# A change to a kernel

A Trainium2 kernel in raw Bass. Each change is traced through the code before it is run; then its result is given, and at the end why.

## The inputs

From the reference program:

~~~python
kernel_name = 'mk_perceiver_d1_seqx_r4_0f7a23'
~~~

The reference program's inputs, by name, type and shape:

~~~text
x: float32 [8, 64, 256]
ctx_1024: float32 [8, 1601, 256]
mask_BxSxS2_bf0: bool [8, 64, 1601]
L0_xattn_Wq: float32 [256, 256]
L0_xattn_bq: float32 [256]
L0_xattn_Wk: float32 [256, 256]
L0_xattn_bk: float32 [256]
L0_xattn_Wv: float32 [256, 256]
L0_xattn_bv: float32 [256]
L0_xattn_Wo: float32 [256, 256]
L0_xattn_bo: float32 [256]
L0_attn_Wq: float32 [16, 16, 256]
L0_attn_bq: float32 [16, 16]
L0_attn_Wk: float32 [16, 16, 256]
L0_attn_bk: float32 [16, 16]
L0_attn_Wv: float32 [16, 16, 256]
L0_attn_bv: float32 [16, 16]
L0_attn_Wo: float32 [256, 256]
L0_attn_bo: float32 [256]
L0_ffn_W_r: float32 [256, 256]
L0_ffn_W_k: float32 [256, 256]
L0_ffn_W_v: float32 [256, 256]
L0_ffn_mu_r: float32 [256]
L0_ffn_mu_k: float32 [256]
~~~

## The kernel

This version passes the check below. Parts that the changes do not touch are left out, as marked.

~~~python
import concourse.bass as bass
from concourse import mybir
from contextlib import ExitStack
# ... lines 4 to 9 stand in the diff
AX = mybir.AxisListType
P = 128
C_ID, C_PAIR, C_HEAD, C_SIDE = 0, 128, 160, 168
CONSTS = 176
class Ring:
    def __init__(self, banks, filled, freed, per_batch=0):
        self.banks, self.filled, self.freed = banks, filled, freed
        self.n, self.turns = len(banks), per_batch // len(banks)
    def bank(self, u):
        return self.banks[u % self.n]
    def count(self, u, batch):
        return batch * self.turns + u // self.n if self.turns else u // self.n
    def wait_free(self, eng, u, batch=0):
        if u >= self.n:
            eng.wait_ge(self.freed[u % self.n], self.count(u, batch))
    def wait_filled(self, eng, u, batch=0):
        eng.wait_ge(self.filled[u % self.n], self.count(u, batch) + 1)
    def last_fills(self, us):
        last = {}
        for u in us:
            last[u % self.n] = u
        return [(n, u // self.n + 1) for n, u in last.items()]
    def wait_taken(self, eng, us, batch=0):
        for n, count in self.last_fills(us):
            eng.wait_ge(self.freed[n], batch * self.turns + count if self.turns else count)
# ... lines 35 to 37 left out
):
    B, LQ, D = x.shape
    LK = ctx.shape[1]
    H = 16
    DK = D // H
    DH = D // P
    G = H // 2
    PAIR = 2 * DK
    KT = -(-LK // P)
    KTAIL = LK - (KT - 1) * P
    KPAD = KT * P
    CH = 402
    NCH = 4
    KS = NCH * CH
    T = B * LQ
    TJ = T // P
    LAST = B - 1
    QSCALE = -1.0 / DK ** 0.5
# ... lines 56 to 61 stand in the diff
    NK = DH * NCH
    SIDE = [
        [("V", 0), ("V", 1), ("V", 2)],
# ... lines 65 to 70 left out
        [],
# ... lines 72 to 78 stand in the diff
            order += [("PT", g, f) for f in range(len(PT_TILES))] + side[g]
        return {item: n for n, item in enumerate(order)}
    USE, USE_LAST = uses(SIDE), uses(SIDE_LAST)
    PER = len(USE)
# ... lines 83 to 88 stand in the diff
        def sem(name):
            return stack.enter_context(nc.semaphore(name))
        context = sb("context", [P, KT, D], F32)
# ... lines 92 to 105 left out
        wo = sb("wo", [P, DH, D], F32)
        attnT = sb("attnT", [P, DH, T], F32)
        xres = sb("xres", [P, TJ, D], F32)
# ... lines 109 to 115 left out
        pair_recip = sb("pair_recip", [P, 4, PAIR], F32)
        recipT = sb("recipT", [P, P], F32)
        prod = sb("prod", [P, 2, LQ], F32)
# ... lines 119 to 124 stand in the diff
        ident = cst[:, C_ID:C_ID + P]
        pair_mask = cst[:, C_PAIR:C_PAIR + PAIR]
        head_mask = cst[:, C_HEAD:C_HEAD + H // DH]
        side_mask = cst[:, C_SIDE:C_SIDE + 2]
        flat_pT = probsT[:, :, :, :].rearrange("p a b c -> p (a b c)")
        flat_p = probs[:, :, :].rearrange("p a b -> p (a b)")
        flat_v = values[:, :, :].rearrange("p a b -> p (a b)")
        flat_c = context[:, :, :].rearrange("p a b -> p (a b)")
        flat_k = keysT[:, :, :, :].rearrange("p a b c -> p (a b c)")
        def part(flat, at, *shape):
            size = 1
            for s in shape:
                size *= s
            v = flat[:, at:at + size]
            if len(shape) == 2:
                return v.rearrange("p (a b) -> p a b", b=shape[1])
            if len(shape) == 3:
                return v.rearrange("p (a b c) -> p a b c", b=shape[1], c=shape[2])
            return v.rearrange("p (a b c d) -> p a b c d", b=shape[1], c=shape[2], d=shape[3])
        xn = part(flat_p, 0, TJ, D)
# ... lines 145 to 150 left out
        score_banks = stack.enter_context(nc.psum_tensor("score_banks", [P, NCH, 512], F32))
        ring_banks = [stack.enter_context(nc.psum_tensor(f"ring{n}", [P, 512], F32)) for n in range(3)]
        pv_bank = stack.enter_context(nc.psum_tensor("pv_bank", [P, 512], F32))
        q_dram = nc.dram_tensor("q_stacks", (B, 3 * PAIR, G, P), F32, kind="Internal").ap()
# ... lines 155 to 162 left out
        stacked = [sem(f"stacked{g}") for g in range(G)]
        tail_w_loaded = sem("tail_w_loaded")
        out_stored = sem("out_stored")
        dve_step = sem("dve_step")
# ... lines 167 to 174 stand in the diff
        mask_ready = sem("mask_ready")
        scores_ready = sem("scores_ready")
        masked_ready = sem("masked_ready")
        probs_ready = sem("probs_ready")
        recip_step = sem("recip_step")
        pair_recip_ready = sem("pair_recip_ready")
        pv_ready = sem("pv_ready")
# ... lines 182 to 228 stand in the diff
            sp.dma_start(xres[:, :, :], x.rearrange("(j b) q d -> (b q) j d", b=2)).then_inc(x_loaded, 16)
            sp.dma_start(cst[:, :], consts).then_inc(x_loaded, 16)
            def load_context(b):
                src = ctx[b] if type(b) is int else \
# ... lines 233 to 313 left out
            for g in range(G):
                sp.wait_ge(stacked[g], 48 * B)
            for n, w in enumerate((sWq, sWk, sWv, sWo, fWr, fWk, fWv)):
                w = w.rearrange("h d e -> (h d) e") if len(w.shape) == 3 else w
# ... lines 318 to 324 stand in the diff
        def _(pool):
            for n, v in enumerate((bq, bk)):
# ... lines 327 to 339 left out
            for n, v in enumerate((mu_r, mu_k)):
                pool.dma_start(mus[:, n, 0, :], v.rearrange("(t p) -> p t", p=P),
                               allow_slow_non_contiguous=True).then_inc(small_loaded, 16)
# ... lines 343 to 357 stand in the diff
                ring.wait_filled(act, u, b)
                src = ring.bank(u)[:, :].rearrange("p (t k) -> p t k", t=DH)[:, :, 0:width]
                copy(ctxT_hi[:, :, 2 * n * P:2 * n * P + width], src).then_inc(hi_ready, 1)
            def keys_hi(n, u, b, first=False):
# ... lines 362 to 366 left out
                nc.scalar.activation(keysT[:, 0, half, c * CH:(c + 1) * CH].bitcast(F32R), ring.bank(u)[:, 0:CH],
                                     ACT.Identity, bias=cols[:, 1, half:half + 1]).then_inc(hi_ready, 1)
            def exps(b, g):
                s = b * G + g
                act.wait_ge(masked_ready, s + 1)
# ... lines 372 to 378 stand in the diff
            act.wait_ge(small_loaded, SMALL)
# ... lines 380 to 384 left out
            def body(b, last):
                for g in range(G):
# ... lines 387 to 399 left out
                    for kind, n in (SIDE_LAST if last else SIDE)[g]:
# ... lines 401 to 403 left out
                        if kind == "W":
                            ring.wait_filled(act, u, b)
                            copy(wT(n)[:, :, :], ring.bank(u)[:, :].rearrange("p (t d) -> p t d", t=DH))\
# ... lines 407 to 440 stand in the diff
            def link(ins):
# ... lines 442 to 466 stand in the diff
                nc.vector.tensor_scalar(qT[:, half, :], ring.bank(u)[:, :], cols[:, 0, half:half + 1], QSCALE,
                                        ALU.add, ALU.mult).then_inc(ring.freed[u % 3], 1)
# ... lines 469 to 475 left out
            flat = [v.rearrange("p a b c d -> p (a b c d)") for v in (q_pair, q_pair_hi, q_pair_lo)]
# ... lines 477 to 521 left out
            def body(b, last):
                made = 0
                for g in range(G):
# ... lines 525 to 529 left out
                    for kind, n in (SIDE_LAST if last else SIDE)[g]:
                        u = use((kind, n), last)
                        if kind == "V":
                            ring.wait_filled(dve, u, b)
                            tiles = min(2, KT - 2 * n)
                            nc.vector.tensor_tensor(
                                values[:, 2 * n:2 * n + tiles, :],
                                ring.bank(u)[:, 0:tiles * D].rearrange("p (t d) -> p t d", d=D),
                                bv_row[:, 0:tiles, :], ALU.add).then_inc(ring.freed[u % 3], 1)
# ... lines 539 to 544 stand in the diff
                        nc.vector.reciprocal(precip[:, :], psums[:, g - 2:g + 2]).then_inc(recip_step, 1)
# ... lines 546 to 549 left out
                    if g % 4 == 3:
# ... lines 551 to 555 left out
                        at = b * LQ
                        dst = attnT[:, g // 4, at:at + LQ] if type(b) is int else attnT[:, g // 4, bass.ds(at, LQ)]
                        nc.vector.tensor_tensor(dst, prod[:, 0, :], prod[:, 1, :], ALU.add).then_inc(pv_free, 1)
# ... lines 559 to 654 stand in the diff
                for n, (a, c) in enumerate(terms):
                    last = nc.tensor.matmul(dst, a, c, start=(n == 0), stop=(n == len(terms) - 1))
                return last
            def context_transposes(n, u, b, wait):
# ... lines 659 to 661 left out
                bank = ring.bank(u)
# ... lines 663 to 677 left out
            def project_values(n, u, b):
                ring.wait_free(pe, u, b)
                for i, t in enumerate(range(2 * n, min(2 * n + 2, KT))):
                    ks = slice(t * P, (t + 1) * P)
                    last = three_passes(ring.bank(u)[:, i * D:(i + 1) * D],
# ... lines 683 to 688 stand in the diff
                if g % 4 == 0:
# ... lines 690 to 718 left out
            def body(b, last_batch):
                for g in range(G):
# ... lines 721 to 733 left out
                    for kind, n in (SIDE_LAST if last_batch else SIDE)[g]:
# ... lines 735 to 739 left out
                        elif kind == "W":
                            ring.wait_free(pe, u, b)
                            if n == 0:
                                pe.wait_ge(tail_w_loaded, 16 * NW)
                            for half in range(DH):
                                for t in range(DH):
                                    at = half * D + t * P
# ... lines 747 to 752 stand in the diff
                            project_keys(n, u, b, False)
                    if g % 4 == 3:
                        need = [use(("PT", i, f), last_batch) for i in range(g - 3, g + 1) for f in range(len(PT_TILES))]
# ... lines 756 to 759 left out
                        for t in range(KT):
                            for p in range(4):
                                ch = (g - 3 + p) * PAIR
                                last = nc.tensor.matmul(pv_bank[p * PAIR:(p + 1) * PAIR, 0:P],
                                                        values[:, t, ch:ch + PAIR], probsT[:, p, t, :],
                                                        start=(t == 0), stop=(t == KT - 1))
                        last.then_inc(pv_ready, 1)
# ... lines 767 to 861 stand in the diff
        "L0_attn_Wq", "L0_attn_bq", "L0_attn_Wk", "L0_attn_bk", "L0_attn_Wv", "L0_attn_bv",
# ... lines 863 to 872 left out
def kernel(**inputs):
# ... lines 874 to 879 left out
    for name in _INS:
        a = _np.ascontiguousarray(inputs[name])
        arrays[f"in_{name}_dram"] = a
        args.append(nc.dram_tensor(f"in_{name}_dram", a.shape, _mybir.dt.from_np(a.dtype), kind="ExternalInput").ap())
    a = shape_constants(_np)
    arrays["in_consts_dram"] = a
    args.append(nc.dram_tensor("in_consts_dram", a.shape, _mybir.dt.from_np(a.dtype), kind="ExternalInput").ap())
    args.append(nc.dram_tensor("out_0_dram", (8, 64, 256), _mybir.dt.float32, kind="ExternalOutput").ap())
# ... lines 888 to 890 left out
~~~

## The check

Each version is built for the chip and then run in the instruction-level simulator with its race detector on. The run must end, and the outputs must be finite and agree with the reference within bounds. A version can fail by a data race, a semaphore race, a deadlock, NaN or inf, wrong values, a read of memory that it has not written, or a refusal by the build. The simulator fills memory that was never written with NaN and refuses most reads of bytes that still belong to an earlier tile.

## Change 1, to the kernel above

~~~diff
--- before.py
+++ after.py
@@ -4,6 +4,7 @@
 F32 = mybir.dt.float32
 F32R = mybir.dt.float32r
 BF16 = mybir.dt.bfloat16
+I32 = mybir.dt.int32
 U8 = mybir.dt.uint8
 ALU = mybir.AluOpType
 ACT = mybir.ActivationFunctionType
@@ -56,6 +57,7 @@
     MASKED = 2.0 ** 60
     PADDED = 2.0 ** 100
     EPS = 1e-5
+    RSQRT_SEED = 0x5F3759DF
     assert T % P == 0 and KS >= LK and CH % 2 == 0 and 2 * LQ == P
     PT_TILES = [range(0, 4), range(4, 7), range(7, 10), range(10, 13)]
     NV = NC = (KT + 1) // 2
@@ -72,7 +74,8 @@
     ]
     NW = 7
     SIDE_LAST = [SIDE[0], SIDE[1], [("V", 6), ("W", 0), ("W", 1)], [("W", 2), ("W", 3)],
-                 [("W", 4), ("W", 5)], [("W", 6)], [], []]
+                 [("W", 4), ("W", 5)], [("W", 6), ("Y", 0), ("Y", 1)], [("Y", 2), ("X", 0), ("X", 1)], [("X", 2)]]
+    EARLY = TJ - 1
     def uses(side):
         order = []
         for g in range(G):
@@ -83,6 +86,12 @@
     FIRST = [("X", 0), ("X", 1), ("Q", 0), ("Q", 1)] + [("C", n) for n in range(NC)] + [("K", n) for n in range(NK)]
     FUSE = {item: n for n, item in enumerate(FIRST)}
     BASE = len(FIRST)
+    STAGES = ["Y", "X", "QK", "V", "S0", "S1", "T0", "T1", "O", "OT", "Y2", "X3", "F", "FV"]
+    SKEW = [0, 2, 4, 5]
+    TAIL = sorted(((n, j) for n in range(len(STAGES)) for j in range(TJ) if j >= EARLY or n >= 2),
+                  key=lambda nj: (nj[0] + SKEW[nj[1]], nj[1]))
+    TAIL = [(STAGES[n], j) for n, j in TAIL]
+    TUSE = {item: n for n, item in enumerate(TAIL)}
     with ExitStack() as stack:
         def sb(name, shape, dt):
             return stack.enter_context(nc.sbuf_tensor(name, shape, dt))
@@ -119,6 +128,8 @@
         stats = sb("stats", [P, TJ, 6], F32)
         mv = sb("mv", [P, TJ, 2], F32)
         rstd = sb("rstd", [P, TJ], F32)
+        newton = sb("newton", [P, 5, TJ], F32)
+        newton_bits = sb("newton_bits", [P, 1, TJ], I32)
         sbv_col = sb("sbv_col", [P, 3, DH], F32)
         sbo_row = sb("sbo_row", [P, D], F32)
         mus = sb("mus", [P, 2, 2, DH], F32)
@@ -167,8 +178,6 @@
         act_step = sem("act_step")
         pads_ready = sem("pads_ready")
         xn_ready = sem("xn_ready")
-        var_ready = sem("var_ready")
-        std_ready = sem("std_ready")
         q_pair_ready = sem("q_pair_ready")
         weights_ready = sem("weights_ready")
         hi_ready = sem("hi_ready")
@@ -182,47 +191,44 @@
         prod_ready = sem("prod_ready")
         pv_free = sem("pv_free")
         ring = Ring(ring_banks, [sem(f"filled{n}") for n in range(3)], [sem(f"freed{n}") for n in range(3)], PER)
-        tail_banks = [score_banks[:, n, :] for n in range(NCH)] + [r[:, :] for r in ring_banks]
-        tring = Ring(tail_banks, [sem(f"tfilled{n}") for n in range(7)], [sem(f"tfreed{n}") for n in range(7)])
+        tail_banks = [score_banks[:, n, :] for n in range(NCH)] + [r[:, :] for r in ring_banks] + [pv_bank[:, :]]
+        tring = Ring(tail_banks, [sem(f"tfilled{n}") for n in range(8)], [sem(f"tfreed{n}") for n in range(8)])
         assert PER % 3 == 0
         def use(item, last=False):
             return BASE + (USE_LAST if last else USE)[item]
-        TAIL = [("Y", j) for j in range(TJ)] + [("X2", 0), ("X2", 1)]
-        TAIL += [("Q2", 0), ("Q2", 1), ("K2", 0), ("K2", 1)] + [("V2", j) for j in range(TJ)]
-        for n in range(TJ * DH + 1):
-            if n < TJ * DH:
-                TAIL.append(("S2", n))
-            if n >= 1:
-                TAIL.append(("P2", n - 1))
-        TAIL += [("O2", 0), ("O2", 1)] + [("Y2", j) for j in range(TJ)] + [("X3", 0), ("X3", 1)]
-        TAIL += [("FK", 0), ("FK", 1)] + [("FR", j) for j in range(TJ)] + [("FV", j) for j in range(TJ)]
-        TUSE = {item: n for n, item in enumerate(TAIL)}
         w_nat = part(flat_k, 0, NW, DH, D)
         wT6 = part(flat_c, 0, 6, DH, D)
         wT1 = sb("wT1", [P, DH, D], F32)
         def wT(n):
             return wT6[:, n] if n < 6 else wT1
         W_Q, W_K, W_V, W_O, W_FR, W_FK, W_FV = range(NW)
-        xn2 = part(flat_p, 0, TJ, D)
-        xnT2 = part(flat_p, TJ * D, DH, T)
-        q2T = part(flat_v, 0, DH, T)
-        k2T = part(flat_v, DH * T, DH, T)
-        k2_diag = part(flat_pT, 0, 2, H // DH, LQ)
-        p2 = part(flat_pT, 1024, 2, H // DH, LQ)
-        p2T = part(flat_pT, 2048, TJ * DH, T)[:, :, :]
-        v2 = part(flat_k, 0, B, G, PAIR)
-        x3T = part(flat_p, TJ * D, DH, T)
-        xprev = part(flat_v, 0, DH, T)
-        xrT = part(flat_pT, 0, DH, T)
-        xkT = part(flat_pT, DH * T, DH, T)
-        kaT = part(flat_pT, 2 * DH * T, DH, T)
-        gate = part(flat_pT, 3 * DH * T, TJ, D)
-        shifted2_ready = sem("shifted2_ready")
-        exp2_ready = sem("exp2_ready")
+        HH = H // DH
+        VW = DK + 1
+        at_k = NW * DH * D
+        xn2 = part(flat_k, at_k, TJ, D)
+        xnT2 = part(flat_k, at_k + TJ * D, TJ, DH, P)
+        q2T = part(flat_k, 0, TJ, DH, P)
+        k2T = part(flat_k, TJ * DH * P, TJ, P)
+        xrT = part(flat_k, TJ * (DH + 1) * P, TJ, DH, P)
+        xkT = part(flat_k, TJ * (2 * DH + 1) * P, TJ, DH, P)
+        k2_diag = part(flat_pT, 0, 2 * DH * 2, HH, LQ)
+        p2T = part(flat_pT, 2 * DH * 2 * HH * LQ, 2 * DH, 4, P)
+        p2 = part(flat_p, 0, 2 * DH, HH, LQ)
+        v2 = part(flat_v, 0, TJ * 2, G, 2 * VW)
+        o2 = part(flat_v, TJ * 2 * G * 2 * VW, TJ, D)
+        kaT, gate = xnT2, xn2
+        xn2_ready = sem("xn2_ready")
+        q2_ready = sem("q2_ready")
         diag_ready = sem("diag_ready")
-        p2_ready = sem("p2_ready")
-        mixed_ready = sem("mixed_ready")
-        small2 = sb("small2", [P, 3, H // DH], F32)
+        ones_ready = sem("ones_ready")
+        p2_ready = [sem("p2_ready0"), sem("p2_ready1")]
+        xn3_ready = sem("xn3_ready")
+        scaled_ready = sem("scaled_ready")
+        relu_ready = sem("relu_ready")
+        ka_ready = sem("ka_ready")
+        sum_ready = sem("sum_ready")
+        small2 = sb("small2", [P, 2, HH], F32)
+        recip2 = sb("recip2", [P, H], F32)
         block = stack.enter_context(nc.Block())
         @block.sync
         def _(sp):
@@ -318,7 +324,7 @@
                 sp.dma_start(w_nat[:, n], w.rearrange("(t p) n -> p t n", p=P)).then_inc(tail_w_loaded, 16)
             out_t = out.rearrange("(j b) q d -> (b q) j d", b=2)
             for j in range(TJ):
-                tring.wait_taken(sp, [TUSE["FV", j]])
+                sp.wait_ge(sum_ready, j + 1)
                 sp.dma_start(out_t[:, j, :], xres[:, j, :]).then_inc(out_stored, 16)
             sp.wait_ge(out_stored, 16 * TJ)
         @block.gpsimd
@@ -343,15 +349,21 @@
             pool.memset(ctxT_hi[:, :, LK:KPAD].bitcast(F32), 0.0).then_inc(pads_ready, 1)
             pool.memset(ctxT_lo[:, :, LK:KPAD].bitcast(F32), 0.0).then_inc(pads_ready, 1)
             pool.memset(mask_add[:, LK:KS], PADDED).then_inc(pads_ready, 1)
+            for j in range(TJ):
+                pool.wait_ge(q2_ready, j + 1)
+                if j >= 2:
+                    tring.wait_filled(pool, TUSE["S1", j - 2])
+                for b2 in range(2):
+                    nc.gpsimd.tensor_tensor(
+                        k2_diag[:, (j % 2) * 4 + 2 + b2],
+                        k2T[:, j, b2 * LQ:(b2 + 1) * LQ].unsqueeze(1).broadcast_to([P, HH, LQ]),
+                        head_mask.unsqueeze(2).broadcast_to([P, HH, LQ]), ALU.mult).then_inc(diag_ready, 1)
         SMALL = 16 * 12
         PADS = 3
         @block.scalar
         def _(act):
             def copy(dst, src):
                 return nc.scalar.activation(dst, src, ACT.Copy)
-            def sqrt_of_variance(n):
-                act.wait_ge(var_ready, n)
-                nc.scalar.activation(rstd[:, :], rstd[:, :], ACT.Sqrt).then_inc(std_ready, 1)
             def context_hi(n, u, b):
                 tiles = min(2, KT - 2 * n)
                 width = P * tiles if n < NC - 1 else KTAIL
@@ -372,7 +384,6 @@
                 nc.scalar.activation(probs[:, g % 2, 0:KS], probs[:, g % 2, 0:KS], ACT.Exp,
                                      bias=xmin[:, g % 2:g % 2 + 1], scale=-1.0,
                                      accum_out=psums[:, g:g + 1]).then_inc(probs_ready, 1)
-            sqrt_of_variance(1)
             for n in range(2):
                 ring.wait_filled(act, FUSE["X", n])
                 copy(xnT[:, n, :], ring.bank(FUSE["X", n])[:, :]).then_inc(ring.freed[FUSE["X", n] % 3], 1)
@@ -407,34 +418,61 @@
                                 .then_inc(ring.freed[u % 3], 1)
                         if kind == "K":
                             keys_hi(n, u, b)
+                        if kind == "X":
+                            ring.wait_filled(act, u, b)
+                            nc.scalar.activation(xnT2[:, n].rearrange("p t c -> p (t c)"), ring.bank(u)[:, 0:D], ACT.Copy)\
+                                .then_inc(ring.freed[u % 3], 1)
             with act.Fori(0, LAST) as b:
                 body(b, False)
             body(LAST, True)
-            def take(item, dst, src=None, func=ACT.Copy, **more):
-                u = TUSE[item]
+            act.wait_ge(pv_free, 2 * B + 1)
+            for stage, j in TAIL:
+                u = TUSE[stage, j]
+                if stage in ("Y", "O", "Y2", "FV"):
+                    continue
                 tring.wait_filled(act, u)
-                nc.scalar.activation(dst, tring.bank(u)[:, :] if src is None else src(tring.bank(u)), func, **more)\
-                    .then_inc(tring.freed[u % tring.n], 1)
-            sqrt_of_variance(2)
-            for n in range(2):
-                take(("X2", n), xnT2[:, n, :])
-            for n in range(DH):
-                take(("Q2", n), q2T[:, n, :], func=ACT.Identity, bias=sbv_col[:, 0, n:n + 1])
-            for n in range(DH):
-                take(("K2", n), k2T[:, n, :], func=ACT.Identity, bias=sbv_col[:, 1, n:n + 1])
-            for n in range(TJ * DH):
-                act.wait_ge(shifted2_ready, n + 1)
-                nc.scalar.activation(p2[:, n % 2], p2[:, n % 2], ACT.Exp, scale=DK ** -0.5).then_inc(exp2_ready, 1)
-                if n >= 1:
-                    take(("P2", n - 1), p2T[:, n - 1])
-            take(("P2", TJ * DH - 1), p2T[:, TJ * DH - 1])
-            for n in range(DH):
-                take(("O2", n), attnT[:, n, :], func=ACT.Identity, bias=sbv_col[:, 2, n:n + 1])
-            sqrt_of_variance(3)
-            for n in range(2):
-                take(("X3", n), x3T[:, n, :])
-            for j in range(TJ):
-                take(("FR", j), gate[:, j, :], src=lambda k: k[:, 0:D], func=ACT.Sigmoid)
+                bank, freed = tring.bank(u), tring.freed[u % tring.n]
+                if stage == "X":
+                    copy(xnT2[:, j].rearrange("p t c -> p (t c)"), bank[:, 0:D]).then_inc(freed, 1)
+                elif stage == "QK":
+                    for half in range(DH):
+                        nc.scalar.activation(q2T[:, j, half], bank[:, half * P:(half + 1) * P],
+                                             ACT.Identity, bias=sbv_col[:, 0, half:half + 1])
+                    nc.scalar.activation(k2T[:, j], bank[:, 3 * P:4 * P], ACT.Identity, bias=sbv_col[:, 1, 1:2])\
+                        .then_inc(q2_ready, 1)
+                elif stage == "V":
+                    for h2 in range(2):
+                        last = nc.scalar.activation(
+                            v2[:, 2 * j:2 * j + 2, :, h2 * VW:h2 * VW + DK].rearrange("p b g d -> p (b g) d"),
+                            bank[:, :].rearrange("p (a h d) -> p a h d", h=2, d=DK)[:, :, h2, :],
+                            ACT.Identity, scale=pair_mask[:, h2 * DK:h2 * DK + 1])
+                    last.then_inc(freed, 1)
+                elif stage in ("S0", "S1"):
+                    half = int(stage[1])
+                    tring.wait_taken(act, [u])
+                    rows = p2[:, (j % 2) * 2 + half]
+                    nc.scalar.activation(rows, rows, ACT.Exp, scale=DK ** -0.5).then_inc(p2_ready[half], 1)
+                elif stage in ("T0", "T1"):
+                    if j >= 2:
+                        tring.wait_filled(act, TUSE["O", j - 2])
+                    copy(p2T[:, (j % 2) * 2 + int(stage[1])], bank[:, :].rearrange("p (g c) -> p g c", c=P))                        .then_inc(freed, 1)
+                elif stage == "OT":
+                    for half in range(DH):
+                        last = nc.scalar.activation(attnT[:, half, j * P:(j + 1) * P], bank[:, half * P:(half + 1) * P],
+                                                    ACT.Identity, bias=sbv_col[:, 2, half:half + 1])
+                    last.then_inc(freed, 1)
+                elif stage == "X3":
+                    for n, dst in ((0, xrT), (1, xkT)):
+                        for half in range(DH):
+                            last = nc.scalar.activation(dst[:, j, half], bank[:, half * P:(half + 1) * P],
+                                                        ACT.Copy, scale=mus[:, n, 0, half:half + 1])
+                    last.then_inc(scaled_ready, 1)
+                elif stage == "F":
+                    keys = kaT[:, j].rearrange("p t c -> p (t c)")
+                    nc.scalar.activation(keys, bank[:, 0:D], ACT.Relu).then_inc(relu_ready, 1)
+                    nc.scalar.activation(gate[:, j], bank[:, D:2 * D], ACT.Tanh, scale=0.5).then_inc(freed, 1)
+                    act.wait_ge(relu_ready, j + 1)
+                    nc.scalar.activation(keys, keys, ACT.Square).then_inc(ka_ready, 1)
         @block.vector
         def _(dve):
             steps = [0]
@@ -442,25 +480,44 @@
                 steps[0] += 1
                 ins.then_inc(dve_step, 1)
                 dve.wait_ge(dve_step, steps[0])
-            def layernorm(n, dst):
-                for j in range(TJ):
+            def layernorm(tiles, dst, ready):
+                j0, n = tiles[0], len(tiles)
+                for j in tiles:
                     last = nc.vector.bn_stats(stats[:, j, :], xres[:, j, :])
                 link(last)
-                for j in range(TJ):
+                for j in tiles:
                     last = nc.vector.bn_aggr(mv[:, j, :], stats[:, j, :])
                 link(last)
-                nc.vector.tensor_scalar(rstd[:, :], mv[:, :, 1], EPS, None, ALU.add).then_inc(var_ready, 1)
-                dve.wait_ge(std_ready, n)
-                link(nc.vector.reciprocal(rstd[:, :], rstd[:, :]))
-                for j in range(TJ):
+                v = [newton[:, i, 0:n] for i in range(3)]
+                y, t, bits = newton[:, 3, 0:n], newton[:, 4, 0:n], newton_bits[:, 0, 0:n]
+                link(nc.vector.tensor_scalar(v[0], mv[:, j0:j0 + n, 1], EPS, None, ALU.add))
+                nc.vector.tensor_scalar(v[1], v[0], 0.25, None, ALU.mult)
+                nc.vector.tensor_scalar(v[2], v[0], 0.0625, None, ALU.mult)
+                link(nc.vector.tensor_scalar(bits, v[0].bitcast(I32), 1, None, ALU.logical_shift_right))
+                link(nc.vector.tensor_scalar(y.bitcast(I32), bits, -1, RSQRT_SEED, ALU.mult, ALU.add))
+                for i in range(3):
+                    if n == 1:
+                        link(nc.vector.scalar_tensor_tensor(out=t, in0=y, scalar=v[i], in1=y, op0=ALU.mult, op1=ALU.mult))
+                    else:
+                        link(nc.vector.tensor_tensor(t, y, y, ALU.mult))
+                        link(nc.vector.tensor_tensor(t, t, v[i], ALU.mult))
+                    link(nc.vector.scalar_tensor_tensor(out=y, in0=t, scalar=-3.0, in1=y, op0=ALU.add, op1=ALU.mult))
+                link(nc.vector.tensor_scalar(rstd[:, j0:j0 + n], y, -0.125, None, ALU.mult))
+                for j in tiles:
                     nc.vector.tensor_scalar(dst[:, j, :], xres[:, j, :], mv[:, j, 0:1], rstd[:, j:j + 1],
-                                            ALU.subtract, ALU.mult).then_inc(xn_ready, 1)
+                                            ALU.subtract, ALU.mult).then_inc(ready, 1)
+            def output_projected(j, bank, freed, wait_sum):
+                nc.vector.tensor_tensor(xres[:, j, :], bank[:, 0:D], xres[:, j, :], ALU.add).then_inc(freed, 1)
+                wait_sum()
+                layernorm([j], xn2, xn2_ready)
+                nc.vector.tensor_tensor(xres[:, j, :], xres[:, j, :], sbo_row[:, :], ALU.add)
             dve.wait_ge(x_loaded, 32)
-            layernorm(1, xn)
+            layernorm(range(TJ), xn, xn_ready)
             dve.wait_ge(w_loaded, 48)
             link(nc.vector.tensor_copy(wk_hi[:, :, :], w_raw[:, 1]))
             nc.vector.tensor_tensor(wk_lo[:, :, :], w_raw[:, 1], wk_hi[:, :, :], ALU.subtract).then_inc(weights_ready, 1)
             dve.wait_ge(small_loaded, SMALL)
+            nc.vector.tensor_scalar(mus[:, :, 1, :], mus[:, :, 0, :], -1.0, 1.0, ALU.mult, ALU.add)
             for half in range(DH):
                 u = FUSE["Q", half]
                 ring.wait_filled(dve, u)
@@ -539,6 +596,11 @@
                         elif kind in "CK":
                             made += 1
                             (context_lo if kind == "C" else keys_lo)(n, u, b, (b + 1) * HI + made)
+                        elif kind == "Y":
+                            if n == 0:
+                                dve.wait_ge(tail_w_loaded, 16 * NW)
+                            ring.wait_filled(dve, u, b)
+                            output_projected(n, ring.bank(u), ring.freed[u % 3], lambda: ring.wait_taken(dve, [u], b))
                     if g % 4 == 2:
                         h = 2 * b + g // 4
                         dve.wait_ge(probs_ready, b * G + g + 2)
@@ -559,96 +621,73 @@
             with dve.Fori(0, LAST) as b:
                 body(b, False)
             body(LAST, True)
-            def bank_of(item):
-                u = TUSE[item]
+            ones = v2.rearrange("p b g (h d) -> p (b g) h d", h=2)[:, :, :, DK]
+            nc.vector.tensor_copy(ones, pair_mask.rearrange("p (h d) -> p h d", h=2)[:, :, 0].unsqueeze(1)
+                                  .broadcast_to([P, TJ * 2 * G, 2])).then_inc(ones_ready, 1)
+            for stage, j in TAIL:
+                if stage in ("X", "V", "T0", "T1", "OT", "F"):
+                    continue
+                u = TUSE[stage, j]
                 tring.wait_filled(dve, u)
-                return tring.bank(u), tring.freed[u % tring.n]
-            for j in range(TJ):
-                y, freed = bank_of(("Y", j))
-                nc.vector.tensor_tensor(xres[:, j, :], y[:, 0:D], xres[:, j, :], ALU.add).then_inc(freed, 1)
-            tring.wait_taken(dve, [TUSE["Y", j] for j in range(TJ)])
-            layernorm(2, xn2)
-            for j in range(TJ):
-                last = nc.vector.tensor_tensor(xres[:, j, :], xres[:, j, :], sbo_row[:, :], ALU.add)
-            link(last)
-            link(nc.vector.tensor_scalar(mus[:, :, 1, :], mus[:, :, 0, :], -1.0, 1.0, ALU.mult, ALU.add))
-            def diag(n):
-                j, half = divmod(n, DH)
-                for b2 in range(2):
-                    m = 2 * n + b2
-                    if m >= 2:
-                        tring.wait_filled(dve, TUSE["S2", (m - 2) // 2])
-                    at = (2 * j + b2) * LQ
-                    nc.vector.tensor_tensor(
-                        k2_diag[:, m % 2], k2T[:, half, at:at + LQ].unsqueeze(1).broadcast_to([P, H // DH, LQ]),
-                        head_mask.unsqueeze(2).broadcast_to([P, H // DH, LQ]), ALU.mult).then_inc(diag_ready, 1)
-            for j in range(TJ):
-                v, freed = bank_of(("V2", j))
-                for b2 in range(2):
-                    last = nc.vector.tensor_tensor(
-                        v2[:, 2 * j + b2], v[:, b2 * D:(b2 + 1) * D].rearrange("p (g c) -> p g c", c=PAIR),
-                        pair_mask.unsqueeze(1).broadcast_to([P, G, PAIR]), ALU.mult)
-                last.then_inc(freed, 1)
-            tring.wait_taken(dve, [TUSE["K2", 0], TUSE["K2", 1]])
-            diag(0)
-            def softmax_end(n):
-                dve.wait_ge(exp2_ready, n + 1)
-                link(nc.vector.tensor_reduce(small2[:, 1, :], p2[:, n % 2], AX.X, ALU.add))
-                link(nc.vector.reciprocal(small2[:, 2, :], small2[:, 1, :]))
-                nc.vector.tensor_tensor(p2[:, n % 2], p2[:, n % 2],
-                                        small2[:, 2, :].unsqueeze(2).broadcast_to([P, H // DH, LQ]),
-                                        ALU.mult).then_inc(p2_ready, 1)
-            for n in range(TJ * DH):
-                if n + 1 < TJ * DH:
-                    diag(n + 1)
-                s, freed = bank_of(("S2", n))
-                s = s[:, :].rearrange("p (h k) -> p h k", k=LQ)
-                link(nc.vector.tensor_reduce(small2[:, 0, :], s, AX.X, ALU.max))
-                if n >= 2:
-                    tring.wait_filled(dve, TUSE["P2", n - 2])
-                nc.vector.tensor_tensor(p2[:, n % 2], s,
-                                        small2[:, 0, :].unsqueeze(2).broadcast_to([P, H // DH, LQ]),
-                                        ALU.subtract).then_inc(freed, 1)
-                tring.wait_taken(dve, [TUSE["S2", n]])
-                nc.vector.engine_nop().then_inc(shifted2_ready, 1)
-                if n >= 1:
-                    softmax_end(n - 1)
-            softmax_end(TJ * DH - 1)
-            for j in range(TJ):
-                y, freed = bank_of(("Y2", j))
-                nc.vector.tensor_tensor(xres[:, j, :], y[:, 0:D], xres[:, j, :], ALU.add).then_inc(freed, 1)
-            tring.wait_taken(dve, [TUSE["Y2", j] for j in range(TJ)])
-            layernorm(3, xn2)
-            xp = xprev.rearrange("p t (b q) -> p t b q", q=LQ)
-            x3 = x3T.rearrange("p t (b q) -> p t b q", q=LQ)
-            link(nc.vector.memset(xp[:, :, :, 0:1], 0.0))
-            tring.wait_taken(dve, [TUSE["X3", 0], TUSE["X3", 1]])
-            for half in range(DH):
-                last = nc.vector.tensor_copy(xp[:, half, :, 1:LQ], x3[:, half, :, 0:LQ - 1])
-            link(last)
-            for n, dst in ((1, xkT), (0, xrT)):
-                for half in range(DH):
-                    last = nc.vector.tensor_scalar(dst[:, half, :], x3T[:, half, :], mus[:, n, 0, half:half + 1], None, ALU.mult)
-                link(last)
-                for half in range(DH):
-                    nc.vector.scalar_tensor_tensor(
-                        out=dst[:, half, :], in0=xprev[:, half, :], scalar=mus[:, n, 1, half:half + 1],
-                        in1=dst[:, half, :], op0=ALU.mult, op1=ALU.add).then_inc(mixed_ready, 1)
-            for half in range(DH):
-                k, freed = bank_of(("FK", half))
-                link(nc.vector.tensor_scalar(kaT[:, half, :], k[:, :], 0.0, None, ALU.max))
-                nc.vector.tensor_tensor(kaT[:, half, :], kaT[:, half, :], kaT[:, half, :], ALU.mult).then_inc(freed, 1)
-            for j in range(TJ):
-                tring.wait_taken(dve, [TUSE["FR", j]])
-                v, freed = bank_of(("FV", j))
-                link(nc.vector.tensor_tensor(gate[:, j, :], v[:, 0:D], gate[:, j, :], ALU.mult))
-                nc.vector.tensor_tensor(xres[:, j, :], gate[:, j, :], xres[:, j, :], ALU.add).then_inc(freed, 1)
+                bank, freed = tring.bank(u), tring.freed[u % tring.n]
+                if stage == "Y":
+                    output_projected(j, bank, freed, lambda: tring.wait_taken(dve, [u]))
+                elif stage == "QK":
+                    if j >= 2:
+                        tring.wait_filled(dve, TUSE["S0", j - 2])
+                    dve.wait_ge(q2_ready, j + 1)
+                    for b2 in range(2):
+                        at = 2 * P + b2 * LQ
+                        last = nc.vector.scalar_tensor_tensor(
+                            out=k2_diag[:, (j % 2) * 4 + b2], in0=bank[:, at:at + LQ].unsqueeze(1).broadcast_to([P, HH, LQ]),
+                            scalar=sbv_col[:, 1, 0:1], in1=head_mask.unsqueeze(2).broadcast_to([P, HH, LQ]),
+                            op0=ALU.add, op1=ALU.mult)
+                    last.then_inc(freed, 1)
+                elif stage in ("S0", "S1"):
+                    half = int(stage[1])
+                    s = bank[:, :].rearrange("p (h k) -> p h k", k=LQ)
+                    link(nc.vector.tensor_reduce(small2[:, half, :], s, AX.X, ALU.max))
+                    if j >= 2:
+                        tring.wait_filled(dve, TUSE["T0" if half == 0 else "T1", j - 2])
+                    nc.vector.tensor_tensor(p2[:, (j % 2) * 2 + half], s,
+                                            small2[:, half, :].unsqueeze(2).broadcast_to([P, HH, LQ]),
+                                            ALU.subtract).then_inc(freed, 1)
+                elif stage == "O":
+                    o = bank[:, 0:G * 2 * VW].rearrange("p (h d) -> p h d", d=VW)
+                    link(nc.vector.reciprocal(recip2[:, :], o[:, :, DK]))
+                    nc.vector.tensor_tensor(o2[:, j].rearrange("p (h d) -> p h d", d=DK), o[:, :, 0:DK],
+                                            recip2[:, :].unsqueeze(2).broadcast_to([P, H, DK]), ALU.mult).then_inc(freed, 1)
+                elif stage == "Y2":
+                    nc.vector.tensor_tensor(xres[:, j, :], bank[:, 0:D], xres[:, j, :], ALU.add).then_inc(freed, 1)
+                    tring.wait_taken(dve, [u])
+                    layernorm([j], xn2, xn3_ready)
+                elif stage == "X3":
+                    dve.wait_ge(scaled_ready, j + 1)
+                    for n, dst in ((0, xrT), (1, xkT)):
+                        for half in range(DH):
+                            mixed = dst[:, j, half].rearrange("p (b q) -> p b q", q=LQ)[:, :, 1:LQ]
+                            before = bank[:, half * P:(half + 1) * P].rearrange("p (b q) -> p b q", q=LQ)[:, :, 0:LQ - 1]
+                            last = nc.vector.scalar_tensor_tensor(
+                                out=mixed, in0=before, scalar=mus[:, n, 1, half:half + 1], in1=mixed,
+                                op0=ALU.mult, op1=ALU.add)
+                    last.then_inc(freed, 1)
+                elif stage == "FV":
+                    tring.wait_taken(dve, [TUSE["F", j]])
+                    nc.vector.scalar_tensor_tensor(out=gate[:, j], in0=gate[:, j], scalar=1.0, in1=bank[:, 0:D],
+                                                   op0=ALU.add, op1=ALU.mult).then_inc(freed, 1)
+                    tring.wait_taken(dve, [u])
+                    nc.vector.scalar_tensor_tensor(out=xres[:, j, :], in0=gate[:, j], scalar=0.5, in1=xres[:, j, :],
+                                                   op0=ALU.mult, op1=ALU.add).then_inc(sum_ready, 1)
         @block.tensor
         def _(pe):
             def transposes(dst, srcs):
                 for n, src in enumerate(srcs):
                     rows, width = src.shape[0], src.shape[1]
                     last = nc.tensor.transpose(dst[0:width, n * P:n * P + rows], src, ident[0:rows, 0:rows])
+                return last
+            def accumulate(dst, terms):
+                for n, (a, c) in enumerate(terms):
+                    last = nc.tensor.matmul(dst, a, c, start=(n == 0), stop=(n == len(terms) - 1))
                 return last
             def three_passes(dst, terms):
                 terms = [t for ah, al, bh, bl in terms for t in ((ah, bh), (al, bh), (ah, bl))]
@@ -683,6 +722,10 @@
                                         [(ctxT_hi[:, d, ks], ctxT_lo[:, d, ks], wv_hi[:, d, :], wv_lo[:, d, :])
                                          for d in range(DH)])
                 last.then_inc(ring.filled[u % 3], 1)
+            def project_output(j, bank, w):
+                return accumulate(bank[:, 0:D], [(attnT[:, t, j * P:(j + 1) * P], w[:, t, :]) for t in range(DH)])
+            def transpose_tokens(j, bank):
+                return transposes(bank, [xn2[:, j, half * P:(half + 1) * P] for half in range(DH)])
             def scores(b, g):
                 if type(b) is not int or b * G + g > 0:
                     pe.wait_ge(masked_ready, b * G + g)
@@ -747,6 +790,13 @@
                                     last = nc.tensor.transpose(ring.bank(u)[:, at:at + P],
                                                                w_nat[:, n, t, half * P:(half + 1) * P], ident)
                             last.then_inc(ring.filled[u % 3], 1)
+                        elif kind == "Y":
+                            ring.wait_free(pe, u, b)
+                            project_output(n, ring.bank(u), wo).then_inc(ring.filled[u % 3], 1)
+                        elif kind == "X":
+                            ring.wait_free(pe, u, b)
+                            pe.wait_ge(xn2_ready, n + 1)
+                            transpose_tokens(n, ring.bank(u)).then_inc(ring.filled[u % 3], 1)
                         else:
                             if n == 0:
                                 ring.wait_taken(pe, [use(("C", m)) for m in range(NC)], b)
@@ -767,95 +817,75 @@
             with pe.Fori(0, LAST) as b:
                 body(b, False)
             body(LAST, True)
-            def fill(item, dst, terms):
-                u = TUSE[item]
-                for n, (a, c) in enumerate(terms):
-                    last = nc.tensor.matmul(dst, a, c, start=(n == 0), stop=(n == len(terms) - 1))
-                return last
-            def begin(item):
-                u = TUSE[item]
-                tring.wait_free(pe, u)
-                return tring.bank(u), tring.filled[u % tring.n]
-            ring.wait_taken(pe, [use(("PT", G - 1, f), True) for f in range(len(PT_TILES))] + [use(("W", NW - 1), True)], LAST)
+            ring.wait_taken(pe, [use(("PT", G - 1, f), True) for f in range(len(PT_TILES))] + [use(("X", EARLY - 1), True)], LAST)
             pe.wait_ge(masked_ready, B * G)
             pe.wait_ge(pv_free, 2 * B + 1)
-            for j in range(TJ):
-                k, filled = begin(("Y", j))
-                fill(("Y", j), k[:, 0:D], [(attnT[:, t, j * P:(j + 1) * P], wo[:, t, :]) for t in range(DH)])\
-                    .then_inc(filled, 1)
-            pe.wait_ge(xn_ready, 2 * TJ)
-            for half in range(DH):
-                k, filled = begin(("X2", half))
-                transposes(k, [xn2[:, j, half * P:(half + 1) * P] for j in range(TJ)]).then_inc(filled, 1)
-            tring.wait_taken(pe, [TUSE["X2", 0], TUSE["X2", 1]])
-            for name, w in (("Q2", W_Q), ("K2", W_K)):
-                for half in range(DH):
-                    k, filled = begin((name, half))
-                    fill((name, half), k[:, :], [(wT(w)[:, t, half * P:(half + 1) * P], xnT2[:, t, :]) for t in range(DH)])\
-                        .then_inc(filled, 1)
-            for j in range(TJ):
-                k, filled = begin(("V2", j))
-                for b2 in range(2):
-                    at = (2 * j + b2) * LQ
-                    for t in range(DH):
-                        for h2 in range(2):
-                            last = nc.tensor.matmul(k[h2 * LQ:(h2 + 1) * LQ, b2 * D:(b2 + 1) * D],
-                                                    xnT2[:, t, at:at + LQ], wT(W_V)[:, t, :],
-                                                    start=(t == 0), stop=(t == DH - 1), skip_group_check=True)
-                last.then_inc(filled, 1)
-            tring.wait_taken(pe, [TUSE["Q2", 0], TUSE["Q2", 1], TUSE["K2", 0], TUSE["K2", 1]])
-            def transpose_p2(n):
-                k, filled = begin(("P2", n))
-                pe.wait_ge(p2_ready, n + 1)
-                flat = p2[:, n % 2].rearrange("p h k -> p (h k)")
-                transposes(k, [flat[:, i * P:(i + 1) * P] for i in range(4)]).then_inc(filled, 1)
-            for n in range(TJ * DH):
-                j, half = divmod(n, DH)
-                k, filled = begin(("S2", n))
-                pe.wait_ge(diag_ready, 2 * n + 2)
-                for b2 in range(2):
-                    at = (2 * j + b2) * LQ
-                    last = nc.tensor.matmul(k[b2 * LQ:(b2 + 1) * LQ, :], q2T[:, half, at:at + LQ],
-                                            k2_diag[:, b2].rearrange("p h k -> p (h k)"), start=True, stop=True)
-                last.then_inc(filled, 1)
-                if n >= 1:
-                    transpose_p2(n - 1)
-            transpose_p2(TJ * DH - 1)
-            tring.wait_taken(pe, [TUSE["V2", j] for j in range(TJ)] + [TUSE["P2", n] for n in range(TJ * DH)])
-            for half in range(DH):
-                k, filled = begin(("O2", half))
-                for b in range(B):
-                    j, b2 = divmod(b, 2)
-                    pT = p2T[:, j * DH + half].rearrange("p (g c) -> p g c", c=P)
-                    for p in range(4):
-                        last = nc.tensor.matmul(k[p * PAIR:(p + 1) * PAIR, b * LQ:(b + 1) * LQ],
-                                                v2[:, b, 4 * half + p, :], pT[:, p, b2 * LQ:(b2 + 1) * LQ],
-                                                start=True, stop=True, skip_group_check=True)
-                last.then_inc(filled, 1)
-            tring.wait_taken(pe, [TUSE["O2", 0], TUSE["O2", 1]])
-            for j in range(TJ):
-                k, filled = begin(("Y2", j))
-                fill(("Y2", j), k[:, 0:D], [(attnT[:, t, j * P:(j + 1) * P], wT(W_O)[:, t, :]) for t in range(DH)])\
-                    .then_inc(filled, 1)
-            pe.wait_ge(xn_ready, 3 * TJ)
-            for half in range(DH):
-                k, filled = begin(("X3", half))
-                transposes(k, [xn2[:, j, half * P:(half + 1) * P] for j in range(TJ)]).then_inc(filled, 1)
-            pe.wait_ge(mixed_ready, 2)
-            for half in range(DH):
-                k, filled = begin(("FK", half))
-                fill(("FK", half), k[:, :], [(wT(W_FK)[:, t, half * P:(half + 1) * P], xkT[:, t, :]) for t in range(DH)])\
-                    .then_inc(filled, 1)
-            pe.wait_ge(mixed_ready, 4)
-            for j in range(TJ):
-                k, filled = begin(("FR", j))
-                fill(("FR", j), k[:, 0:D], [(xrT[:, t, j * P:(j + 1) * P], wT(W_FR)[:, t, :]) for t in range(DH)])\
-                    .then_inc(filled, 1)
-            tring.wait_taken(pe, [TUSE["FK", 0], TUSE["FK", 1]])
-            for j in range(TJ):
-                k, filled = begin(("FV", j))
-                fill(("FV", j), k[:, 0:D], [(kaT[:, t, j * P:(j + 1) * P], wT(W_FV)[:, t, :]) for t in range(DH)])\
-                    .then_inc(filled, 1)
+            for stage, j in TAIL:
+                u = TUSE[stage, j]
+                tring.wait_free(pe, u)
+                bank = tring.bank(u)
+                if stage == "Y":
+                    last = project_output(j, bank, wo)
+                elif stage == "X":
+                    pe.wait_ge(xn2_ready, j + 1)
+                    last = transpose_tokens(j, bank)
+                elif stage == "QK":
+                    if j >= EARLY:
+                        tring.wait_taken(pe, [TUSE["X", j]])
+                    for n, w in enumerate((W_Q, W_K)):
+                        for half in range(DH):
+                            at = (n * DH + half) * P
+                            last = accumulate(bank[:, at:at + P], [(wT(w)[:, t, half * P:(half + 1) * P], xnT2[:, j, t])
+                                                                   for t in range(DH)])
+                elif stage == "V":
+                    for b2 in range(2):
+                        for t in range(DH):
+                            for h2 in range(2):
+                                last = nc.tensor.matmul(bank[h2 * LQ:(h2 + 1) * LQ, b2 * D:(b2 + 1) * D],
+                                                        xnT2[:, j, t, b2 * LQ:(b2 + 1) * LQ], wT(W_V)[:, t, :],
+                                                        start=(t == 0), stop=(t == DH - 1), skip_group_check=True)
+                elif stage in ("S0", "S1"):
+                    half = int(stage[1])
+                    tring.wait_taken(pe, [TUSE["QK", j]])
+                    if half:
+                        pe.wait_ge(diag_ready, 2 * j + 2)
+                    for b2 in range(2):
+                        last = nc.tensor.matmul(bank[b2 * LQ:(b2 + 1) * LQ, :], q2T[:, j, half, b2 * LQ:(b2 + 1) * LQ],
+                                                k2_diag[:, (j % 2) * 4 + half * 2 + b2].rearrange("p h k -> p (h k)"),
+                                                start=True, stop=True)
+                elif stage in ("T0", "T1"):
+                    half = int(stage[1])
+                    pe.wait_ge(p2_ready[half], j + 1)
+                    flat = p2[:, (j % 2) * 2 + half].rearrange("p h k -> p (h k)")
+                    last = transposes(bank, [flat[:, i * P:(i + 1) * P] for i in range(4)])
+                elif stage == "O":
+                    tring.wait_taken(pe, [TUSE[s, j] for s in ("V", "T0", "T1")])
+                    if j == 0:
+                        pe.wait_ge(ones_ready, 1)
+                    for g in range(G):
+                        for b2 in range(2):
+                            last = nc.tensor.matmul(bank[b2 * LQ:(b2 + 1) * LQ, g * 2 * VW:(g + 1) * 2 * VW],
+                                                    p2T[:, (j % 2) * 2 + g // 4, g % 4, b2 * LQ:(b2 + 1) * LQ],
+                                                    v2[:, 2 * j + b2, g, :], start=True, stop=True, skip_group_check=True)
+                elif stage == "OT":
+                    tring.wait_taken(pe, [TUSE["O", j]])
+                    last = transposes(bank, [o2[:, j, half * P:(half + 1) * P] for half in range(DH)])
+                elif stage == "Y2":
+                    tring.wait_taken(pe, [TUSE["OT", j]])
+                    last = project_output(j, bank, wT(W_O))
+                elif stage == "X3":
+                    pe.wait_ge(xn3_ready, j + 1)
+                    last = transpose_tokens(j, bank)
+                elif stage == "F":
+                    tring.wait_taken(pe, [TUSE["X3", j]])
+                    for half in range(DH):
+                        accumulate(bank[:, half * P:(half + 1) * P],
+                                   [(wT(W_FK)[:, t, half * P:(half + 1) * P], xkT[:, j, t]) for t in range(DH)])
+                    last = accumulate(bank[:, D:2 * D], [(xrT[:, j, t], wT(W_FR)[:, t, :]) for t in range(DH)])
+                else:
+                    pe.wait_ge(ka_ready, j + 1)
+                    last = accumulate(bank[:, 0:D], [(kaT[:, j, t], wT(W_FV)[:, t, :]) for t in range(DH)])
+                last.then_inc(tring.filled[u % tring.n], 1)
 _INS = ["x", "ctx_1024", "mask_BxSxS2_bf0",
         "L0_xattn_Wq", "L0_xattn_bq", "L0_xattn_Wk", "L0_xattn_bk", "L0_xattn_Wv", "L0_xattn_bv",
         "L0_xattn_Wo", "L0_xattn_bo",
~~~

### Trace

1. Hunks in order.
   - Adds I32 and RSQRT_SEED.
   - SIDE_LAST gains Y0..Y2 and X0..X2 on the ring in the last batch, EARLY = 3.
   - TAIL becomes a skewed list of (stage, tile).
   - Adds `newton`, `newton_bits`; drops var_ready and std_ready.
   - `tring` takes `pv_bank` as an eighth bank; the tail aliases over flat_k, flat_pT, flat_p and flat_v are redrawn, with new semaphores.
   - SP stores on `sum_ready`; pool builds half of `k2_diag`.
   - ACT, DVE and PE tails are rewritten per tile; the square root moves to DVE.

2. Aliases, in fp32 elements (B=8, D=256, TJ=4, DH=2, HH=8, VW=17).
   - flat_k: `w_nat` 0..3584, `xn2` to 4608, `xnT2` to 5632. If `keysT` is two parts by DH by KS, it holds 6432; its declaration is left out. `q2T` 0..1024, `k2T` to 1536, `xrT` to 2560, `xkT` to 3584, exactly over `w_nat`.
   - flat_pT: `k2_diag` 0..4096, `p2T` to 6144, within 4·13·128 = 6656 as the PV indices imply.
   - flat_v: `v2` 2176, `o2` to 3200, within 13·256 = 3328.
   - flat_p: `p2` 2048, within 2·1664.
   New SBUF is about 150 bytes a partition, so no sum is needed.

3. Does DVE overwrite live keys when Y0 writes `xn2` at g=5 of the last batch? SP issues the weight loads after `sp.wait_ge(stacked[g], 48 * B)` for every g, and DVE does `dve.wait_ge(tail_w_loaded, 16 * NW)` at n == 0. The earlier version put `w_nat` over 0..3584, which already reaches the second part, under that same SP wait. The stack DMAs themselves are unprinted; the printed chain orders the write behind them.

4. Is `attnT` ready for Y0..Y2? They need batches 0..5. DVE adds `pv_free` once per half batch. The PE wait before PV at g=3 (lines 756-759) is left out, but one bank is reused, so PE at the last batch's g=3 must already be behind batch 6's evacuation; Y starts at g=5. The load of `wo` is not printed; the removed tail used it with no wait of its own, so the wait for it stands earlier.

5. Ring counts. The last five last-batch uses are PT(7,0..3) and X2, covering all three banks. The tail's `wait_taken` lists exactly these, in increasing order, so `last_fills` keeps the right one. It therefore also covers X0, X1 and all W copies, which is what QK0..QK2 need with no X wait of their own. X waits `xn2_ready` n+1: X0 at g=6 needs Y0 of g=5, X2 at g=7 needs Y2 of g=6. No cycle.

6. `link` in the Y branch uses a Python counter, which would fail inside Fori. Y is only in SIDE_LAST and `body(LAST, True)` is unrolled.

7. Newton. y0 ≈ r. Pass 0: y(vy²−3) = −2r1. Pass 1 with v/4: t = v·r1², y = 4·r2. Pass 2 with v/16: −8·r3, times −0.125 = r3. Sign and factor agree. The integer step on an fp32 ALU rounds near 1.6e9 to a multiple of 128, about 1e-5 of a mantissa, harmless for a seed. The shift is a separate instruction from the arithmetic. v[1] and v[2] are not linked themselves, but the linked shift follows them on the in-order queue before their first read. For n == 1, `scalar=v[i]` is [P,1], a legal pointer scalar.

8. TAIL positions: QK0 0, V0 1, S0_0 2, QK1 3, S1_0 4, V1 5, Y3 6, T0_0 7, S0_1 8, QK2 9, X3 (tile 3 of stage X) 10, T1_0 11, S1_1 12, V2 13, QK3 14, O0 15, T0_1 16, S0_2 17, V3 18, ..., T0_2 25, ..., FV3 49. That is 12·4+2 = 50. First 8 uses skip `wait_free`; bank 7 is `pv_bank`, covered by `pe.wait_ge(pv_free, 2 * B + 1)`; score banks by `masked_ready`.

9. Does each stage free its bank once, after all readers? Y, S, O, Y2, FV: DVE. X, V, T, OT: ACT. QK: ACT increments only `q2_ready`; DVE waits it and then frees. Stage X3: ACT `scaled_ready`, then DVE frees. F: ACT's Tanh frees, after the Relu in order. ACT and DVE never share a bank at one time, so the bank collision described in the Trainium skill's "PSUM — Partial Sum Buffer" is excluded.

10. Slot reuse by j % 2.
   - `k2_diag`: DVE waits S0_{j-2}, pool waits S1_{j-2}; QK2 at 9 against S0_0 at 2.
   - `p2`: S0_2 (17) waits T0_0 (7); S0_3 (22) waits T0_1 (16).
   - `p2T`: T0_2 (25) waits O0 (15).
   All waits look backwards in PE's order, so no deadlock there. ACT's Exp has `tring.wait_taken(act, [u])`; PE's transpose has `p2_ready[half]`. Pool's first write over `probsT` follows `q2_ready`, hence PE's fill after PV.

11. Does `xn2`/`gate` or `xnT2`/`kaT` collide? `gate[:, j]` is written in F, filled after PE's X3 transpose of that tile; `xn2` is rewritten at Y2, after its X; `kaT[:, j]` after QK and V of j. Each is behind a later PE completion.

12. Values of O. `p2T` chunk g%4 has rows (h2, key); `v2` has the masked columns h2·17+d and the mask itself in column 16. `ones` is [P,64,2], source [P,1,2] broadcast to 64. Output width 272 fits a bank; o[:, :, 16] is the sum, never 0 since its largest term is exp(0). `ones_ready` is waited at j == 0, V through `wait_taken`. The value bias is added in OT, since weights sum to one. DVE's ones write follows its own final PV evacuation.

13. PSUM groups: QK, V and F complete each accumulation before the next start in that quadrant; V's h2 halves lie in different quadrants. As the page cited in step 9 puts it, a start clears only written-bits, so finished columns stay.

14. X3: ACT scales by mu, DVE adds previous token times (1−mu) for 1..63; token 0 keeps mu·x, as the zeroed `xprev` gave. DVE writes `mus[:, :, 1, :]` early, with many linked steps before use. Gate: 0.5·(1+tanh(x/2)) is the sigmoid. Its final add waits `wait_taken(dve, [u])`; SP waits `sum_ready` j+1 in tile order.

15. Operands: pool touches only SBUF; DVE takes one PSUM tensor at most. ACT.Copy with a [P,1] scale fits ScalarE's scale operand; whether the builder has a further rule is not printed.

16. Weighing: no fault found. The riskiest access is DVE's early `xn2` write over `keysT`, closed by `dve.wait_ge(tail_w_loaded, 16 * NW)`. The remainder is unseen declarations and the integer and scale operands. The forecast is a pass.

Verdict before the run: it passes the check (chance of passing: 80 in 100).

### Result

The version passed the check.

## Why change 1 passed

A near version failed with a data race:

~~~text
PsumBankConflict: PSUM bank conflict (core 0): Activation READ(score_banks) and the earlier DVE READ(score_banks) both use PSUM bank 0, partitions 0-31, and nothing orders them: the earlier instruction is DVE instruction #474 and engine Activation is only synchronized with DVE instructions through #472.
[cut]
~~~

From that version to this one:

~~~diff
--- before.py
+++ after.py
@@ -636,7 +636,6 @@
                     if j >= 2:
                         tring.wait_filled(dve, TUSE["S0", j - 2])
+                    dve.wait_ge(q2_ready, j + 1)
                     for b2 in range(2):
-                        if b2:
-                            dve.wait_ge(q2_ready, j + 1)
                         at = 2 * P + b2 * LQ
                         last = nc.vector.scalar_tensor_tensor(
~~~

The easiest place to break is the QK bank, which two engines read. ScalarE reads its columns 0 to 255 and 384 to 511 for `q2T` and `k2T`; VectorE reads columns 256 to 383 for `k2_diag`. All 512 fp32 columns are one 2 KiB bank, and both engines start from the same `filled` count.

`dve.wait_ge(q2_ready, j + 1)` now stands before `for b2 in range(2):`. ScalarE puts `q2_ready` on the last of its three reads, so both VectorE reads follow them. VectorE then frees the bank, so PE cannot refill it early.

The near version waited only under `if b2:`. Its first `scalar_tensor_tensor` (b2 = 0) could read beside ScalarE. The message shows this: an Activation read and an earlier DVE read of `score_banks`, bank 0, with nothing ordering them. The pair is likely tile 0 of QK, whose use 0 falls on bank 0; the message does not name the stage.

The message states the conflict. The Trainium skill's "PSUM — Partial Sum Buffer" supports it: two engines on one bank and quadrant collide, read against read and at disjoint columns included.

The trace in hindsight. The forecast was right. Step 9 decided it: "ACT increments only `q2_ready`; DVE waits it and then frees", with the bank collision named. It did not quote the wait or remark that it must precede both `b2` trips, and step 16 ranked the early `xn2` write as riskier. Recounted and confirmed: the alias ends of step 2, the Newton factors −2, 4, −8 of step 7, the 50 uses and their positions in step 8, width 272 in step 12. Steps 2, 3, 4 and 15 rested partly on left-out lines: the `keysT` declaration, the stack DMAs, the wait before PV, the builder's rule for a [P,1] scale. The pass settles these for the checker; the chip itself is not run.

To carry over. When a change lets ScalarE and VectorE both read one PSUM bank and quadrant, check that a wait covering one engine's last read stands before the other's first read in every loop trip, even where both only read and the columns are disjoint.
